# A change to a kernel

A Trainium2 kernel in raw Bass. Each change is traced through the code before it is run; then its result is given, and at the end why.

## The inputs

From the reference program:

~~~python
kernel_name = 'mk_decoder_preln_d1_seqx_r4_c10cc1'
~~~

The reference program's inputs, by name, type and shape:

~~~text
x: float32 [2, 512, 1024]
pos_BxS: int32 [2, 512]
ctx_1024: float32 [2, 1024, 256]
L0_attn_q_weight: float32 [1024, 1024]
L0_attn_q_scale: float32 [1024]
L0_attn_k_weight: float32 [256, 1024]
L0_attn_k_scale: float32 [256]
L0_attn_v_weight: float32 [256, 1024]
L0_attn_v_scale: float32 [256]
L0_attn_o_weight: float32 [1024, 1024]
L0_attn_o_scale: float32 [1024]
L0_xattn_attn_read_w: float32 [256, 3, 4]
L0_xattn_attn_read_g: float32 [768]
L0_xattn_attn_read_b: float32 [768]
L0_xattn_qkv_w: float32 [3, 256, 256]
L0_xattn_attn_wod_w: float32 [264, 256]
L0_xattn_attn_wab_w: float32 [112, 256]
L0_xattn_attn_wab_b: float32 [112]
L0_xattn_attn_du_w: float32 [256, 8]
L0_xattn_attn_du_b: float32 [256]
L0_xattn_mlp_read_w: float32 [256, 2, 4]
L0_xattn_mlp_read_g: float32 [512]
L0_xattn_mlp_read_b: float32 [512]
L0_xattn_mlp_wod_w: float32 [264, 1024]
L0_xattn_mlp_wab_w: float32 [112, 1024]
L0_xattn_mlp_wab_b: float32 [112]
L0_xattn_mlp_du_w: float32 [256, 8]
L0_xattn_mlp_du_b: float32 [256]
L0_ffn_gate: float32 [8, 16]
L0_ffn_kernel: float32 [1024, 1024]
L0_ffn_bias: float32 [1024]
L0_ffn_lora_A: float32 [16, 32, 1024]
L0_ffn_lora_B: float32 [16, 1024, 32]
L0_ffn_lora_A_shared: float32 [32, 1024]
L0_ffn_lora_B_shared: float32 [1024, 32]
~~~

## The kernel

This version passes the check below. Parts that the changes do not touch are left out, as marked.

~~~python
from contextlib import ExitStack
import numpy as np
import concourse.bass as bass
from concourse import mybir
F32 = mybir.dt.float32
F32R = mybir.dt.float32r
F16 = mybir.dt.float16
BF16 = mybir.dt.bfloat16
I32 = mybir.dt.int32
ALU = mybir.AluOpType
ACT = mybir.ActivationFunctionType
AX_X = mybir.AxisListType.X
ds = bass.ds
P = 128
B, S, D = 2, 512, 1024
T = B * S
NT = T // P
KC = D // P
QT = S // P
# ... lines 20 to 23 left out
QKV = D + 2 * KVD
A_SCALE = float(1.0 / np.sqrt(A_HD))
A_MAX = 3 * A_HD
A_ROWS = A_MAX + 2
# ... lines 28 to 34 stand in the diff
V_GAIN = 4.0
H, C, RH = 256, 4, 16
HS, DR, M = H // RH, 8, 1024
X_NH = 16
X_HD = H // X_NH
HALF = X_HD // 2
HC = P // C
NQ = 4
X_QUADS = X_NH // NQ
XI = X_QUADS * B
X_MAX = 3 * X_HD
X_ROWS = X_MAX + 2
X_LEAD = 12
X_SCORE_TILES = [(j + 2 * half, qt) for j in range(2) for half, qt in ((0, 0), (1, 3), (0, 3), (1, 0), (0, 1), (1, 2), (0, 2), (1, 1))]
X_PROB_TILES = [(kt, j + 2 * half) for kts in ((0, 3), (1, 2)) for j in range(2) for half, kt in ((1, kts[0]), (0, kts[1]), (1, kts[1]), (0, kts[0]))]
X_SCALE = float(1.0 / np.sqrt(X_HD))
N_A = (C - 1) * RH
N_AB = 2 * N_A + RH
N_Z = H + N_A
N_W = H + N_AB + DR
# ... lines 55 to 79 left out
def build_program(nc, d, out):
    ctx = ExitStack()
    with ctx:
        def sb(name, shape, dt=F32):
            return ctx.enter_context(nc.sbuf_tensor(name, shape, dt))
# ... lines 85 to 88 left out
        psum = ctx.enter_context(nc.psum_tensor("psum", [P, 8, 512], F32))
        cols = sb("cols", [P, N_COLS])
        rows = sb("rows", [P, N_ROWS])
        ident = sb("ident", [P, P])
        minus_half = sb("minus_half", [P, 4])
# ... lines 94 to 98 left out
        trig = sb("trig", [P, 3, NT, HALF])
# ... lines 100 to 105 left out
        x1 = region_x[:, :].rearrange("p (t n) -> p t n", t=NT)
        attT_hi, attT_lo = (region_a[:, n * KC * T // 2:(n + 1) * KC * T // 2].bitcast(F16).rearrange("p (i s) -> p i s", s=S) for n in range(2))
        o_in_hi, o_in_lo = (x.rearrange("p (c b) s -> p c (b s)", b=B) for x in (attT_hi, attT_lo))
        kern = region_a[:, :].bitcast(F16).rearrange("p (w c n) -> p w c n", w=2, c=KC)
# ... lines 110 to 117 left out
        x_in = region_p[:, 0:2 * D].rearrange("p (u n) -> p u n", u=2)
# ... lines 119 to 123 left out
        ang = region_p[:, _o:_o + NT * HALF].rearrange("p (t f) -> p t f", f=HALF)
        _o += NT * HALF
        trig_n, trig_r = (region_p[:, _o + n * 2 * NT * HALF:_o + (n + 1) * 2 * NT * HALF].rearrange("p (k t f) -> p k t f", k=2, f=HALF)
                          for n in range(2))
        ops = sb("ops", [P, 2 * XI * 2 * S], F16)
        qa_op = [ops[:, u * A_REP * S:(u + 1) * A_REP * S].rearrange("p (j n) -> p j n", j=A_REP) for u in range(OPS)]
        k_ops = ops[:, OPS * A_REP * S:OPS * (A_REP + 1) * S]
        k_op = [k_ops[:, u * S:(u + 1) * S] for u in range(OPS)]
        hi_st = sb("hi_st", [P, S], F16)
        lo_st = sb("lo_st", [P, S], F16)
# ... lines 134 to 139 stand in the diff
        mv = sb("mv", [P, 2, 2])
        ve = sb("ve", [P, 2, 1])
        rstd = sb("rstd", [P, 2, 1])
        v_all = sb("v_all", [P, NT, KVD])
        v_heads = v_all[:].rearrange("p a b -> p (a b)").rearrange("p (g t e) -> p g t e", g=A_KV, e=A_HD)
        v_steps = v_all[:].rearrange("p a b -> p (a b)").rearrange("p (i n) -> p i n", n=QT * A_HD)
        v_g = sb("v_g", [P, 3, QT, A_HD])
        mean_w = v_g[:].rearrange("p b t e -> p (b t e)")[:, 0:P]
        m_neg = sb("m_neg", [P, 3, 16])
# ... lines 149 to 154 stand in the diff
        wqkv = region_w[:, _o:_o + 6 * H].rearrange("p (s n) -> p s n", s=6)
        lora_bt = region_w[:, _o:_o + D]
        lora_at = region_w[:, _o + D:_o + D + KC * R2].bitcast(F16).rearrange("p (c w r) -> p c w r", c=KC, w=2)
        y0 = region_p[:, 2 * D:3 * D]
        h_st = region_p[:, 3 * D:4 * D]
        yn = sb("yn", [P, 3 * H])
        hT = v_all[:].rearrange("p t n -> p (t n)")[:, 0:D].rearrange("p (c n) -> p c n", c=KC)
        pair_sum = region_p[:, :].rearrange("p (b j n) -> p b j n", b=2, j=A_REP)
        prob_x = [region_p[:, 0:NQ * S], region_p[:, NQ * S:NQ * (2 * S - P)], region_w[:, 0:NQ * 2 * P], region_p[:, NQ * (2 * S - P):]]
        prob_x = [prob_x[k].rearrange("p (j n) -> p j n", j=NQ) for k in range(QT)]
        xo_sb = [v_all[:].rearrange("p t n -> p (t n)")[:, n * S:(n + 1) * S] for n in range(2)]
# ... lines 166 to 169 left out
        ynT = sb("ynT", [P, 6, P])
        den_inv, den_sel, spread = ynT[:, 0, :], ynT[:, 1, :].rearrange("p (k e) -> p k e", k=QT), ynT[:, 2:, :]
        x_mask = v_g[:].rearrange("p b t e -> p (b t e)")[:, 0:S // 2].bitcast(BF16)
        x_masked = [c_o[:, 0:S], c_o[:, S:2 * S], region_w[:, NQ * 2 * P:3 * S]]
        rot = yn[:, 0:2 * H]
        rope_a = yn[:, 2 * H:3 * H]
        mvs = sb("mvs", [P, 2 * NT])
        ves = sb("ves", [P, 1])
        rstds = sb("rstds", [P, NT])
        st3 = sb("st3", [P, 3, 2, 6])
        mv3 = sb("mv3", [P, 3, 2])
        ve3 = sb("ve3", [P, 3])
        rs3 = sb("rs3", [P, 3])
# ... lines 183 to 195 left out
        with nc.sbuf_tensor("sign_o_all", [P, KC, D], F16) as sign_o:
# ... lines 197 to 199 left out
        qx_op, kx_op = ([ops[:, (n * XI + u) * 2 * S:(n * XI + u + 1) * 2 * S].rearrange("p (j n) -> p j n", j=2) for u in range(XI)] for n in range(2))
        write1 = region_s[:, 0:2 * N_W].rearrange("p (k n) -> p k n", k=2)
        write2 = region_s[:, 2 * N_W:10 * N_W].rearrange("p (k n) -> p k n", k=KC)
# ... lines 203 to 205 left out
        lora_as = ynT[:].rearrange("p c n -> p (c n)")[:, 0:KC * RANK].rearrange("p (c r) -> p c r", c=KC)
        w_st = region_w[:, 3 * S:4 * S]
        w_hi, w_lo = (region_w[:, 4 * S + n * S // 2:4 * S + (n + 1) * S // 2].bitcast(F16) for n in range(2))
        lora_a = kv_in.rearrange("p c n -> p (c n)").rearrange("p (k n) -> p k n", k=R4)
        lora_b = ops[:, 0:R4 * 2 * D].bitcast(F32).rearrange("p (k n) -> p k n", k=R4)
        gate, gate_s = (region_w[:, 2 * D + n * NT * R8:2 * D + (n + 1) * NT * R8] for n in range(2))
        a_hi, a_lo = (region_p[:, n * D:(n + 1) * D].bitcast(F16).rearrange("p (b c r) -> p b c r", b=NT, c=KC) for n in range(2))
        b_eff = ops[:, OPS * A_REP * S:OPS * A_REP * S + 4 * D].bitcast(F32).rearrange("p (m n) -> p m n", m=2)
        def wait_apart(eng, *waits):
            waits = [(semaphore, eng.to_reg(value)) for semaphore, value in waits]
            eng.wait_ge(s_const, 48)
            for semaphore, value in waits:
# ... lines 218 to 223 stand in the diff
        def wait_weights(eng, c, o=False):
            eng.wait_ge(w_loaded[c % 2], 16 * (c // 2 + 1) + (0 if c % 2 else 32) + (64 if o else 0))
        def run_rounds(eng, round_):
            round_(0, 0, True, False, False, False)
            round_(1, 1, True, True, False, False)
            round_(2, 0, True, True, True, False)
            with eng.Fori(0, (NT - 4) // 2) as it:
                for u in (1, 0):
                    round_(it * 2 + 4 - u, u, True, True, True, True)
# ... lines 233 to 235 left out
        a_scr = scratch("a_scr", [2, NT, P, KC * RANK], F16)
        kern_scr = scratch("kern_scr", [2, P, 2 * KC, S], F16)
# ... lines 238 to 245 left out
        x_slot = [sem(f"x_slot{u}_loaded") for u in range(4)]
        w_loaded = [sem(f"w_loaded{u}") for u in range(2)]
        signs_done, abs_summed = sem("signs_done"), sem("abs_summed")
        made = sem("constants_made")
# ... lines 250 to 264 left out
        o_copied, den_rec, att_ready, att_hi_ready, att_lo_ready = sem("o_copied"), sem("den_rec"), sem("att_ready"), sem("att_hi_ready"), sem("att_lo_ready")
        lora_loaded, lora_mm, lora_ready, lora_stored = sem("lora_loaded"), sem("lora_mm"), sem("lora_ready"), sem("lora_stored")
        xw_loaded = sem("xw_loaded")
        op_mm, y0_ready, x1_ready = sem("op_mm"), sem("y0_ready"), sem("x1_ready")
        l_step, l_rstd, h_ready = sem("l_step"), sem("l_rstd"), sem("h_ready")
        hT_mm, hT_ready, y_mm = sem("hT_mm"), sem("hT_ready"), sem("y_mm")
        y_step, y_rstd, yn_ready = sem("y_step"), sem("y_rstd"), sem("yn_ready")
        ynT_mm, ynT_ready, qkv_mm = sem("ynT_mm"), sem("ynT_ready"), sem("qkv_mm")
        rope_step, vx_ready, rT_mm, r_hi, r_lo, qk_stored = (sem(n) for n in (
            "rope_step", "vx_ready", "rT_mm", "r_hi", "r_lo", "qk_stored"))
        xq_loaded = [sem(f"xq_loaded{u}") for u in range(4)]
        xm_loaded = sem("xm_loaded")
        xs_mm, xs_max, xmT_done, xm_hi, xm_lo = sem("xs_mm"), sem("xs_max"), sem("xmT_done"), sem("xm_hi"), sem("xm_lo")
# ... lines 278 to 280 left out
        w2_loaded, kern_loaded, lo_loaded = sem("w2_loaded"), sem("kern_loaded"), sem("lo_loaded")
        y_loaded, yT_ready = [sem(f"y_loaded{u}") for u in range(2)], sem("yT_ready")
        w_moved, w_hi_ready, w_lo_ready = sem("w_moved"), sem("w_hi_ready"), sem("w_lo_ready")
# ... lines 284 to 294 left out
        def _(sp):
            def load_x(i):
                sp.dma_start(x_a[:, i, :], d["x"][i * P:(i + 1) * P, :]).then_inc(x_slot[i % 4], 16)
# ... lines 298 to 375 left out
            sp.sem_inc(st_mm, 48)
# ... lines 377 to 381 left out
            sp.wait_ge(made, 5)
# ... lines 383 to 388 left out
            load_kern(0)
            for i in range(Q_EARLY, NI):
                store_q(i)
                if i == Q_EARLY + 5:
# ... lines 393 to 399 stand in the diff
            def store_kern(i):
                wait_apart(sp, (w_lo_ready, i + 1))
                for n, part in enumerate((w_hi, w_lo)):
                    sp.dma_start(kern_scr[n, :, ds(i, 1), :], part.unsqueeze(1)).then_inc(w_moved, 16)
# ... lines 404 to 411 left out
            for k in range(2, NI - 2):
# ... lines 413 to 416 left out
                if k % 3 == 0:
                    sp.dma_start(ctx_parts[:, k // 3 - 1, :], d["ctx"].rearrange("p w k n -> p (w k) n")[:, k // 3 - 1, :]).then_inc(xw_loaded, 16)
            sp.dma_start(wqkv, d["wqkv"].rearrange("p o k n -> p (o k) n")).then_inc(xw_loaded, 16)
# ... lines 420 to 423 left out
            sp.dma_start(read1, d["read1"]).then_inc(xw_loaded, 16)
            sp.wait_ge(den_done, 2 * NI + 2)
            load_x(0, 0)
            load_x(1, 1)
            load_max(NI - 1)
            store_kern(NI - 1)
            def store_qk(i):
                sp.wait_ge(r_hi, i + 1)
                sp.wait_ge(r_lo, i + 2)
                for side, slots in enumerate(((hi_st, hi_st, lo_st), (hi_st, lo_st, hi_st))):
                    for c, src in enumerate(slots):
                        for m in range(2):
                            at = (2 * side + m) * P
                            sp.dma_start(qk_scr[side, m * 8:(m + 1) * 8, c, :, i * P:(i + 1) * P], src[:, at:at + P]).then_inc(qk_stored, 16)
            def load_heads(i):
                u, b, qd = i % 4, i // X_QUADS, i % X_QUADS
                for side, dst in enumerate((qx_op[i], kx_op[i])):
                    for a in range(2):
# ... lines 442 to 457 stand in the diff
                for r, src in ((X_MAX, m_hi), (X_MAX + 1, m_lo)):
                    sp.dma_start(qx_op[i][r:P:64].rearrange("a j n -> a (j n)"), src[:]).then_inc(xm_loaded, 16)
            def store_y(i):
                u, b, qd = i % 2, i // X_QUADS, i % X_QUADS
                sp.wait_ge(xo_copied, i + 1)
                sp.dma_start(y_scr.rearrange("h e t -> (h e) t")[qd * P:(qd + 1) * P, b * S:(b + 1) * S], xo_sb[u]).then_inc(y_stored[u], 16)
            def by_token(scr, b):
                return scr[:, b * S:(b + 1) * S].rearrange("h (c n) -> h c n", c=P // X_NH)
            def load_sums(b):
                for u in range(2):
                    sp.wait_ge(y_stored[u], 16 * 2 * (b + 1))
                sp.dma_start(x_den[:, b, :], by_token(y_scr[:, X_HD, :], b)).then_inc(xden_moved, 16)
# ... lines 470 to 472 left out
            def load_y(i):
# ... lines 474 to 477 left out
                for k in range(2):
                    sp.dma_start(y_raw[u][:, k, :], y_scr[k * 8:(k + 1) * 8, 0:X_HD, i * P:(i + 1) * P]).then_inc(y_loaded[u], 16)
# ... lines 480 to 517 left out
            sp.sem_inc(f_mm, 1)
# ... lines 519 to 527 left out
                store_out(i)
            sp.wait_ge(out_stored, 16 * NT + 16)
        @block.gpsimd
        def _(pool):
# ... lines 532 to 537 stand in the diff
            def inverse_root(i):
                u = i % 2
                pool.wait_ge(ln_step, 4 * i + 4)
                pool.tensor_tensor(rstd[:, u, :], ve[:, u, :], minus_half[:, 0:1], ALU.pow).then_inc(ln_rstd, 1)
            pool.wait_ge(made, 4)
# ... lines 543 to 546 left out
            pool.memset(k_ops[A_MAX:A_ROWS, :].bitcast(F32), ONES).then_inc(made, 1)
            pool.wait_ge(made, 5)
            def values(i):
                if not (isinstance(i, int) and i < 3):
                    pool.wait_ge(pv_done, 4 * i - 4)
                pool.tensor_copy(v_g[:, i % 3].rearrange("p t e -> p (t e)").unsqueeze(1), v_steps[:, ds(i, 1), :]).then_inc(vg_ready, 1)
            def pair(i, n):
                pool.wait_ge(p_ready, 16 * i + 8 * n + 11)
                pool.wait_ge(den_done, 2 * i + n + 1)
                pool.tensor_tensor(pair_sum[:, n], prob_a[:, 2 * n], prob_a[:, 2 * n + 1], ALU.add).then_inc(pair_ready, 1)
            def split(i):
                pool.wait_ge(att_hi_ready, i + 1)
                pool.tensor_tensor(attT_lo[:, ds(i, 1), :], att.unsqueeze(1), attT_hi[:, ds(i, 1), :], ALU.subtract).then_inc(att_lo_ready, 1)
            def step(k, done=3, last=False):
                if not last:
                    values(k + 1)
                if done > 0:
                    pair(k - 1, 1)
                if done > 1:
# ... lines 566 to 571 stand in the diff
                pool.memset(den_sel[:, n, n * A_HD // QT:(n + 1) * A_HD // QT], 1.0).then_inc(made, 1)
                pool.tensor_copy(spread[:, n, :].rearrange("p (j e) -> p j e", j=A_REP),
                                 ident[:, n * A_HD // QT:P:A_HD].unsqueeze(2).broadcast_to([P, A_REP, A_HD])).then_inc(made, 1)
            pool.sem_inc(att_lo_ready, 1)
            pool.sem_inc(att_ready, 1)
            pool.sem_inc(den_done, 2)
# ... lines 578 to 586 left out
            step(NI - 2)
            step(NI - 1, last=True)
            pair(NI - 1, 1)
# ... lines 590 to 616 stand in the diff
                    pool.wait_ge(xp_ready, 16 * i + n + 1)
                    pool.affine_select(out=prob_x[kt][:, j, 0:P], in_=prob_x[kt][:, j, 0:P], compare_op=ALU.is_ge, fill=0.0, base=0,
                                       pattern=[[1, P]], channel_multiplier=-1).then_inc(xp_masked, 1)
                if i == 3:
# ... lines 621 to 627 stand in the diff
                if i > 0:
                    pool.wait_ge(W["w_mm"][0], i)
                pool.tensor_tensor(yT, y_raw[u], y_inv[u], ALU.mult).then_inc(yT_ready, 1)
            def write(k, i, h):
# ... lines 632 to 634 left out
                pool.tensor_tensor(a3, sp_b[:, 0:H].rearrange("p (s r) -> p s r", s=HS).unsqueeze(3).broadcast_to([P, HS, RH, C - 1]),
                                   sp_b[:, H:].rearrange("p (r c) -> p r c", r=RH).unsqueeze(1).broadcast_to([P, HS, RH, C - 1]),
                                   ALU.mult).then_inc(W["da_ready"][k], 1)
                pool.wait_ge(W["abar_ready"][k], i + 1)
                pool.tensor_tensor(h_a.rearrange("p (s r c) -> p s r c", s=HS, r=RH), h3[:, :, :, 0:C - 1], a3,
                                   ALU.mult).then_inc(W["ha_ready"][k], 1)
            def round_(i, u, first, second, dense, done):
                if first:
# ... lines 643 to 646 left out
                    pool.tensor_tensor(rs3[:, 0:2], ve3[:, 0:2], minus_half[:, 0:2], ALU.pow).then_inc(y2_rstd, 1)
# ... lines 648 to 655 left out
        def _(act):
# ... lines 657 to 743 left out
            def kern_hi(i):
                act.wait_ge(w_moved, 48 * i + 16)
                act.activation(w_hi, w_st, ACT.Copy, scale=F_GAIN).then_inc(w_hi_ready, 1)
            def step(k, done=3, last=False):
                for n in range(16):
# ... lines 749 to 755 left out
                    if n == 9 and not last:
# ... lines 757 to 762 left out
            step(NI - 1, last=True)
            att_hi(NI - 2)
            copy_values(NI - 1)
            att_hi(NI - 1)
# ... lines 767 to 810 stand in the diff
                        act.wait_ge(xpv_done, 2 * i - 1 + n // 8)
                    act.wait_ge(xst_mm, 16 * i + n + 1)
                    act.activation(prob_x[kt][:, j, :], psum[:, 4 + (16 * i + n) % 3, 0:S - kt * P], ACT.Exp, scale=X_SCALE).then_inc(xp_ready, 1)
                    if n == 5 and i > 0:
                        x_copy_out(i - 1)
                    if n == 8 and i + 1 < XI:
                        x_max_hi(i + 1)
            x_copy_out(XI - 1)
            def low_first(i):
                act.wait_ge(W["w_mm"][0], i + 1)
                act.activation(low[0], psum[0:DR, 1, 0:P], ACT.Copy).then_inc(W["low_ready"][0], 1)
            def low_second(i):
                act.wait_ge(W["w_mm"][1], 2 * i + 1)
                act.activation(low_in, psum[:, 2, H + N_AB:N_W], ACT.Copy).then_inc(W["low_ready"][1], 1)
            def low_turned(i):
                act.wait_ge(W["w_mm"][1], 2 * i + 2)
                act.activation(low[1], psum[0:DR, 3, 0:P], ACT.Copy).then_inc(W["low_ready"][1], 1)
# ... lines 828 to 879 left out
        def _(dve):
# ... lines 881 to 1069 left out
            def split_lo(i):
                dve.wait_ge(att_hi_ready, i + 1)
                dve.tensor_tensor(attT_lo[:, i, :], att, attT_hi[:, i, :], ALU.subtract).then_inc(att_lo_ready, 1)
            normalise(NI - 2)
            split_lo(NI - 2)
            invert(NI - 1)
# ... lines 1076 to 1109 stand in the diff
                dve.tensor_scalar(ve3[:], mv3[:, :, 1], LN_EPS, None, ALU.add).then_inc(y_step, 1)
                dve.wait_ge(y_rstd, i + 1)
                dve.wait_ge(rT_mm, i + 1)
                for o in range(3):
                    for h in range(2):
                        dve.tensor_scalar(yn[:, o * H + h * P:o * H + (h + 1) * P].rearrange("p (c n) -> p c n", c=4), y[h][:, :, o, :],
# ... lines 1116 to 1126 stand in the diff
                    dve.tensor_tensor(other, qk[:, :, 1 - e, :], angle(0 if e else 2), ALU.mult).then_inc(rope_step, 1)
                    dve.wait_ge(rope_step, 6 * i + 9 + 2 * e)
                    dve.tensor_tensor(to[:, :, e, :], to[:, :, e, :], other, ALU.add).then_inc(rope_step, 1)
# ... lines 1130 to 1153 stand in the diff
                dve.tensor_tensor(m_lo[:], psum[0:16, 3, 0:P], m_hi[:], ALU.subtract).then_inc(xm_lo, 1)
# ... lines 1155 to 1175 stand in the diff
                    k, m = i + 1 + (n + X_LEAD) // 16, (n + X_LEAD) % 16
                    if k < XI:
                        x_maximum(k, m)
                    if n == 8 and i + 1 < XI:
                        x_max_lo(i + 1)
                    if n == 12 and i == 5:
                        x_invert(0)
            def write_begin(k, i):
# ... lines 1184 to 1187 left out
                dve.tensor_tensor(z_b[:, 0:H], psum[:, bank + 1, H:2 * H], rows[:, slice(*ROWS[f"du{k + 1}"])], ALU.add).then_inc(w["z_ready"], 1)
                dve.tensor_tensor(z_b[:, H:], psum[:, bank, H:N_Z], wab[:, 0:N_A], ALU.add).then_inc(w["z_ready"], 1)
                dve.tensor_tensor(ab_b, psum[:, bank, N_Z:H + N_AB], wab[:, N_A:], ALU.add).then_inc(w["z_ready"], 1)
                dve.wait_ge(w["z_ready"], (4 - k) * i + 4 - k)
                dve.scalar_tensor_tensor(e_b, z_b, -1.0, z_b, ALU.mult, ALU.max).then_inc(w["az_ready"], 1)
# ... lines 1193 to 1304 left out
        def _(pe):
# ... lines 1306 to 1430 left out
            def values(i, kt, last=False):
# ... lines 1432 to 1437 left out
                for j in range(A_REP):
                    mm = pe.matmul(psum[j * 32:(j + 1) * 32, 6, :], v_g[:, i % 3, kt, :], prob_a[:, kt, j, :], start=(kt == 0), stop=(kt == QT - 1))
                mm.then_inc(pv_done, 1)
            def denominators(i, n):
# ... lines 1442 to 1444 left out
                for q in range(QT):
                    for j in range(A_REP):
                        mm = pe.matmul(psum[j * 32:(j + 1) * 32, 7, 0:P], den_sel[:, q, :], pair_sum[:, n, j, q * P:(q + 1) * P],
                                       start=(n == 0 and q == 0), stop=(n == 1 and q == QT - 1))
                mm.then_inc(den_done, 1)
            def spread_inverse(i):
                pe.wait_ge(den_rec, i + 1)
                for q in range(QT):
                    mm = pe.matmul(psum[:, 7, q * P:(q + 1) * P], spread[:, q, :], den_inv, start=True, stop=True)
# ... lines 1454 to 1483 left out
            def out_proj(i, h, begin=0, end=2 * KC):
                if begin == 0:
                    pe.wait_ge(y0_ready, 2 * i + 1 + h)
                for n in range(begin, end):
                    mm = pe.matmul(psum[:, h, :], (o_in_hi, o_in_lo)[n % 2][:, n // 2, ds(i * P, P)], sign_o[:, n // 2, h * 512:(h + 1) * 512],
                                   start=(n == 0), stop=(n == 2 * KC - 1))
                if end == 2 * KC:
                    mm.then_inc(op_mm, 1)
            def turn(bank, src, n, done):
                for c in range(n):
                    mm = pe.transpose(psum[:, bank + c // 4, (c % 4) * P:(c % 4 + 1) * P], src[:, c * P:(c + 1) * P], ident[:])
                mm.then_inc(done, 1)
            denominators(NI - 1, 0)
            pe.wait_ge(att_hi_ready, NI - 1)
            pe.wait_ge(att_lo_ready, NI)
            pe.sem_inc(y0_ready, 2)
            out_proj(0, 0)
# ... lines 1501 to 1577 stand in the diff
                          qx_op[i][at:at + X_ROWS, j % 2, kt * P:], start=True, stop=True).then_inc(xst_mm, 1)
            def x_sums(i, half):
                pe.wait_ge(xp_masked, 16 * i + 8 * half + 8)
                if half == 0 and i > 0:
                    pe.wait_ge(xo_copied, i)
                b, qd = i // X_QUADS, i % X_QUADS
                for kt in ((0, 3), (1, 2))[half]:
                    for j in range(NQ):
                        h = (qd * NQ + j) * 32
# ... lines 1587 to 1602 stand in the diff
                    if n % 2 == 1:
                        x_shifted(i, n)
                    if k < XI:
                        x_score(k, m)
                    if n % 2 == 0:
                        x_shifted(i, n)
                    if n == 7 and i + 1 < XI:
                        x_turn_max(i + 1)
# ... lines 1611 to 1614 left out
            x_sums(XI - 1, 1)
            def products_1():
                for c in range(2):
                    pe.matmul(psum[:, 0, 0:H + N_AB], yT[:, c, :], write1[:, c, 0:H + N_AB], start=(c == 0), stop=(c == 1))
                for c in range(2):
                    mm = pe.matmul(psum[0:DR, 1, 0:P], write1[:, c, H + N_AB:], yT[:, c, :], start=(c == 0), stop=(c == 1))
                mm.then_inc(W["w_mm"][0], 1)
            def products_2(part):
                for c in part:
                    mm = pe.matmul(psum[:, 2, 0:N_W], mlpT[:, c, :], write2[:, c, :], start=(c == 0), stop=(c == KC - 1))
# ... lines 1625 to 1639 left out
            def round_(i, u, first, second, dense, done):
# ... lines 1641 to 1666 left out
                if dense:
                    dense_hi(0, range(KC))
                    pe.wait_ge(fT_lo_ready, 2 * i - 2)
                    for c in range(KC):
                        mm = pe.matmul(psum[0:R2, 5, 0:P], lora_at[:, c, 0, :], fT_lo[:, c, :], start=False, stop=(c == KC - 1))
# ... lines 1672 to 1678 left out
                if first:
                    pe.wait_ge(h2T_ready, 2 * i + 2)
                    for c in range(KC):
                        mm = pe.matmul(psum[:, 6, c * 2 * HC:(c + 1) * 2 * HC], hT[:, c, :], read2[:, c, :], start=True, stop=True)
# ... lines 1683 to 1691 left out
                if first:
                    pe.wait_ge(y2T_ready, 4 * i + 4)
                    for n, bank in ((0, 0), (1, 6)):
                        for f in range(KC):
                            for k in range(2):
                                mm = pe.matmul(psum[:, bank + f // 4, (f % 4) * P:(f % 4 + 1) * P], ctx_w[:, n, k, f * P:(f + 1) * P], ynT[:, 2 * n + k, :],
                                               start=(k == 0), stop=(k == 1))
                        mm.then_inc(gu_mm, 1)
                if dense:
                    dense_lo(1, range(5, KC))
                    for h in range(2):
                        mm = pe.matmul(psum[:, 4 + h, :], axT, lora_bt[0:R2 + 1, h * 512:(h + 1) * 512], start=False, stop=True)
                    mm.then_inc(f_mm, 1)
# ... lines 1705 to 1711 stand in the diff
            run_rounds(pe, round_)
def kernel(**inputs):
    import concourse.bacc as bacc
# ... lines 1715 to 1721 left out
    return r.results[0]["out"].reshape(B, S, D)
# ... lines 1723 to 1763 left out
~~~

## The check

Each version is built for the chip and then run in the instruction-level simulator with its race detector on. The run must end, and the outputs must be finite and agree with the reference within bounds. A version can fail by a data race, a semaphore race, a deadlock, NaN or inf, wrong values, a read of memory that it has not written, or a refusal by the build. The simulator fills memory that was never written with NaN and refuses most reads of bytes that still belong to an earlier tile. The race detector takes semaphore waits and drains, with what follows from them, as order. Queue order serves between TensorE's matmuls and transposes, except in the row-tile case below; on another engine it does not order a compute instruction's write after an earlier compute instruction's read, whatever the distance. It also counts as data races, when nothing orders them, two engines on one PSUM bank and 32-partition quadrant, reads included; two matmuls from different row tiles of one tiling mode into one bank and quadrant; and two Pool instructions in which different Q7 cores both read or both write the same 16 partitions, the cores being counted from each operand's start partition. A wait on an engine's compute instruction covers its earlier compute instructions. Most reads of SBUF or PSUM bytes last written under another tensor's name are refused, padding included.

## Change 1, to the kernel above

~~~diff
--- before.py
+++ after.py
@@ -28,7 +28,7 @@
 NI = A_KV * B
 Q_BANKS = (0, 4, 5, 7)
 Q_EARLY = NI // 2
-OP_HT, OP_YN = 8, 15
+OP_ROT = 4
 LEAD = 10
 OPS = 6
 ONES = float(np.full(2, 1, np.float16).view(np.float32)[0])
@@ -134,6 +134,7 @@
         stage = [(hi_st[:], lo_st[:])] + [(qa_op[4 + n // 2][:, n % 2 * 2, :], qa_op[4 + n // 2][:, n % 2 * 2 + 1, :]) for n in range(3)]
         stage_late = [tuple(region_a[:, at + n * S // 2:at + (n + 1) * S // 2].bitcast(F16) for n in range(2))
                       for at in (2 * D, 3 * D, 6 * D, 7 * D)]
+        ones = sb("ones", [P, P], F16)
         m_hi = sb("m_hi", [16, P], F16)
         m_lo = sb("m_lo", [16, P], F16)
         st = sb("st", [P, 2, 2, 6])
@@ -149,6 +150,7 @@
         o_sb, den_sb, att = (region_w[:, n * S:(n + 1) * S] for n in range(3))
         v_x = region_w[:, 3 * S:3 * S + NT * 2 * H].rearrange("p (t n) -> p t n", t=NT)
         _o = 3 * S + NT * 2 * H
+        v_ones = v_x.rearrange("p t (h e) -> p t h e", e=32)[:, :, :, X_HD:]
         ctx_parts = region_w[:, _o:_o + 4 * M].rearrange("p (w n) -> p w n", w=4)
         ctx_w = region_w[:, _o:_o + 4 * M].rearrange("p (w k n) -> p w k n", w=2, k=2)
         _o += 4 * M
@@ -218,6 +220,9 @@
                 eng.wait_ge(semaphore, value)
         def stage_q(i):
             return stage[i % 4] if i < Q_EARLY else stage_late[i % 4]
+        def x_score_bank(i, m):
+            return m % 2 if i == 0 else (16 * i + m) % 3
+        X_FILL = {5: ((), (), range(0, 2)), 6: (range(2, 3), range(3, 4), range(4, 10)), 7: (range(10, 11), range(11, 12), range(12, 16))}
         def early_scores(i, half):
             n = 4 * (i - Q_EARLY) + 2 * half
             return range(n, min(n + 2, 16 + LEAD))
@@ -393,7 +398,7 @@
                     load_max(0)
                 store_adapters(i - Q_EARLY)
             def load_x(i, u):
-                sp.dma_start(x_in[:, u, :], d["x"][ds(i * P, P), :] if not isinstance(i, int) else d["x"][i * P:(i + 1) * P, :]).then_inc(x_slot[u], 16)
+                sp.dma_start(x_in[:, u, :], d["x"][i * P:(i + 1) * P, :]).then_inc(x_slot[u], 16)
             for u in range(4):
                 sp.wait_ge(staged_out[u], K_STORED + 32 * NI // 4)
             sp.wait_ge(c_ready, 6 + 2 * R4)
@@ -442,16 +447,21 @@
                         h = qd * NQ + 2 * a
                         sp.dma_start(dst[64 * a:64 * a + X_MAX],
                                      qk_scr[side, h:h + 2, :, :, b * S:(b + 1) * S].rearrange("j c d n -> (c d) j n")).then_inc(xq_loaded[u], 16)
+            for i in range(2, 4):
+                sp.wait_ge(x1_ready, i - 1)
+                load_x(i, i % 2)
             for i in range(NT - 1):
-                if i + 2 < NT:
-                    sp.wait_ge(x1_ready, i + 1)
-                    load_x(i + 2, i % 2)
-                store_qk(i)
                 if i == NT // 2:
-                    sp.wait_ge(made, 17)
                     sp.wait_ge(qk_stored, 192 * (NT // 2) + 192)
                 if i >= NT // 2:
                     load_heads(i - NT // 2)
+                store_qk(i)
+                if i + 4 < NT:
+                    sp.wait_ge(x1_ready, i + 3)
+                    load_x(i + 4, i % 2)
+                if i == 0:
+                    for a in (0, 64):
+                        sp.dma_start(ops[a + X_MAX:a + X_ROWS, XI * 2 * S:], ones[:]).then_inc(xm_loaded, 16)
             def load_max(i):
                 sp.wait_ge(xm_hi, i + 1)
                 sp.wait_ge(xm_lo, i + 1)
@@ -532,6 +542,7 @@
             pool.memset(ident[:], 0.0).then_inc(made, 1)
             pool.memset(mean_w, 1.0 / D).then_inc(made, 1)
             pool.memset(minus_half[:], -0.5).then_inc(made, 1)
+            pool.memset(ones[:].bitcast(F32), ONES)
             pool.wait_ge(made, 1)
             pool.affine_select(out=ident[:], in_=ident[:], compare_op=ALU.not_equal, fill=1.0, base=0,
                                pattern=[[-1, P]], channel_multiplier=1).then_inc(made, 1)
@@ -566,6 +577,7 @@
                     split(k - 2)
                 pair(k, 0)
             pool.wait_ge(qk_lo, NI + 4)
+            pool.memset(v_ones[:, 2:], 1.0)
             pool.memset(den_sel, 0.0).then_inc(made, 1)
             pool.wait_ge(made, 6)
             for n in range(QT):
@@ -590,27 +602,31 @@
             pool.wait_ge(att_lo_ready, NI + 1)
             pool.wait_ge(pv_done, 4 + QT * NI)
             pool.wait_ge(w_moved, 48 * NI)
-            pool.memset(v_x, 1.0).then_inc(made, 1)
-            for i in range(NT):
+            pool.memset(v_ones[:, 0:2], 1.0).then_inc(made, 1)
+            def norm_root(i):
                 pool.wait_ge(l_step, 5 * i + 5)
                 pool.tensor_tensor(rstds[:, i:i + 1], ves[:], minus_half[:, 0:1], ALU.pow).then_inc(l_rstd, 1)
-                if i == 1:
-                    pool.wait_ge(l_rstd, 2)
-                    for r in (32, 96):
-                        pool.memset(ops[r:r + 32, XI * 2 * S:].bitcast(F32), ONES).then_inc(made, 1)
-                    pool.wait_ge(made, 17)
+            def read_root(i):
+                pool.wait_ge(y_step, 10 * i + 10)
+                pool.tensor_tensor(rs3[:], ve3[:], minus_half[:, 0:3], ALU.pow).then_inc(y_rstd, 1)
+            norm_root(0)
+            norm_root(1)
+            for i in range(NT):
+                read_root(i)
+                if i == 0:
+                    pool.wait_ge(y_rstd, 1)
                     pool.memset(x_mask, 0.0).then_inc(made, 1)
-                    pool.wait_ge(made, 18)
+                    pool.wait_ge(made, 16)
                     pool.affine_select(out=x_mask[:, S - P:], in_=x_mask[:, S - P:], compare_op=ALU.is_ge, fill=-1e30, base=0,
                                        pattern=[[-1, P]], channel_multiplier=1).then_inc(made, 1)
-                pool.wait_ge(y_step, 10 * i + 10)
-                pool.tensor_tensor(rs3[:], ve3[:], minus_half[:, 0:3], ALU.pow).then_inc(y_rstd, 1)
+                if i + 2 < NT:
+                    norm_root(i + 2)
             def split_shared():
                 pool.wait_ge(xw_loaded, 16 * 7)
                 pool.tensor_scalar(lora_as, lora_as, F_GAIN, None, ALU.mult).then_inc(made, 1)
-                pool.wait_ge(made, 20)
+                pool.wait_ge(made, 18)
                 pool.tensor_copy(lora_at[:, :, 0, RANK:], lora_as).then_inc(made, 1)
-                pool.wait_ge(made, 21)
+                pool.wait_ge(made, 19)
                 pool.tensor_tensor(lora_at[:, :, 1, RANK:], lora_as, lora_at[:, :, 0, RANK:], ALU.subtract).then_inc(made, 1)
             for i in range(XI):
                 for n, (kt, j) in enumerate(X_PROB_TILES):
@@ -621,7 +637,7 @@
                     split_shared()
             pool.wait_ge(xp_masked, 16 * XI)
             pool.memset(axT[R2:R2 + 1, :], F_GAIN).then_inc(made, 1)
-            pool.wait_ge(made, 23)
+            pool.wait_ge(made, 21)
             def attended(i):
                 u = i % 2
                 pool.wait_ge(y_loaded[u], 64 * (i // 2 + 1))
@@ -767,44 +783,48 @@
             act.wait_ge(made, 15)
             g0, b0 = COLS["g1"][0], COLS["b1"][0]
             act.sem_inc(qk_stored, 192)
+            def x_max_hi(i):
+                act.wait_ge(xmT_done, i + 1)
+                if i > 0:
+                    act.wait_ge(xm_loaded, 32 * i + 32)
+                act.activation(m_hi[:], psum[0:16, 3, 0:P], ACT.Copy).then_inc(xm_hi, 1)
             def rotated_hi(i):
                 act.wait_ge(rT_mm, i + 2)
                 act.wait_ge(qk_stored, 192 * i + 192)
-                act.activation(hi_st[:], psum[:, 6, :], ACT.Copy).then_inc(r_hi, 1)
-            def x_round(i, first=False):
+                act.activation(hi_st[:], psum[:, 6 if i == NT - 1 else 2, :], ACT.Copy).then_inc(r_hi, 1)
+            def copy_turned(i):
                 act.wait_ge(hT_mm, i + 1)
                 for h in range(2):
                     act.activation(hT[:, 4 * h:4 * h + 4, :], psum[:, 2 + h, :].rearrange("p (c n) -> p c n", c=4), ACT.Copy).then_inc(hT_ready, 1)
-                if not first:
+            def load_later():
+                act.wait_ge(op_mm, 2 * NT)
+                act.dma_start(write1, d["write1"]).then_inc(w2_loaded, 16)
+                act.dma_start(write2, d["write2"]).then_inc(w2_loaded, 16)
+                act.wait_ge(w_moved, 48 * NI)
+                act.dma_start(kern.rearrange("p w c n -> p w (c n)"), kern_scr.rearrange("w p c n -> p w (c n)")).then_inc(kern_loaded, 16)
+            copy_turned(0)
+            for i in range(NT):
+                if i > 0:
                     rotated_hi(i - 1)
                 act.wait_ge(ynT_mm, i + 1)
                 for n in range(6):
                     act.activation(ynT[:, n, :], psum[:, 6 + n // 4, (n % 4) * P:(n % 4 + 1) * P], ACT.Identity,
                                    scale=cols[:, g0 + n:g0 + n + 1], bias=cols[:, b0 + n:b0 + n + 1]).then_inc(ynT_ready, 1)
+                if i + 1 < NT:
+                    copy_turned(i + 1)
+                else:
+                    x_max_hi(0)
                 act.wait_ge(qkv_mm, i + 1)
-                act.activation(v_x[:, ds(i, 1), :].rearrange("p o (h e) -> p (o h) e", e=32)[:, :, 0:X_HD],
-                               psum[:, 5, 0:H].rearrange("p (h e) -> p h e", e=X_HD), ACT.Copy).then_inc(vx_ready, 1)
-            x_round(0, first=True)
-            with act.Fori(1, NT - 1) as i:
-                x_round(i)
-            act.wait_ge(op_mm, 2 * NT)
-            act.dma_start(write1, d["write1"]).then_inc(w2_loaded, 16)
-            act.dma_start(write2, d["write2"]).then_inc(w2_loaded, 16)
-            act.wait_ge(w_moved, 48 * NI)
-            act.dma_start(kern.rearrange("p w c n -> p w (c n)"), kern_scr.rearrange("w p c n -> p w (c n)")).then_inc(kern_loaded, 16)
-            x_round(NT - 1)
+                act.activation(v_x[:, i, :].rearrange("p (h e) -> p h e", e=32)[:, :, 0:X_HD],
+                               psum[:, 7, 0:H].rearrange("p (h e) -> p h e", e=X_HD), ACT.Copy).then_inc(vx_ready, 1)
+                if i == NT - 2:
+                    load_later()
             rotated_hi(NT - 1)
-            def x_max_hi(i):
-                act.wait_ge(xmT_done, i + 1)
-                if i > 0:
-                    act.wait_ge(xm_loaded, 32 * i)
-                act.activation(m_hi[:], psum[0:16, 3, 0:P], ACT.Copy).then_inc(xm_hi, 1)
             def x_copy_out(i):
                 act.wait_ge(xpv_done, 2 * i + 2)
                 if i >= 2:
                     act.wait_ge(y_stored[i % 2], 16 * (i // 2))
                 act.activation(xo_sb[i % 2], psum[:, 7, :], ACT.Copy).then_inc(xo_copied, 1)
-            x_max_hi(0)
             for i in range(XI):
                 for n, (kt, j) in enumerate(X_PROB_TILES):
                     if i > 0 and n % 8 == 0:
@@ -1076,34 +1096,34 @@
             normalise(NI - 1)
             split_lo(NI - 1)
             dve.wait_ge(trig_done, 4)
-            def residual(i, u, use, h_done):
+            def residual(i):
+                u = i % 2
                 for h in range(2):
                     dve.wait_ge(op_mm, 2 * i + h + 1)
-                    if h == 0 and h_done is not None:
-                        dve.wait_ge(hT_mm, h_done)
                     dve.scalar_tensor_tensor(y0[:, h * 512:(h + 1) * 512], psum[:, h, :], 1.0 / V_GAIN, c_o[:, h * 512:(h + 1) * 512],
                                              ALU.mult, ALU.mult).then_inc(y0_ready, 1)
                 dve.wait_ge(y0_ready, 2 * i + 4)
-                dve.wait_ge(x_slot[u], 32 + 16 * use)
-                dve.tensor_tensor(x1[:, ds(i, 1), :], y0.unsqueeze(1), x_in[:, u:u + 1, :], ALU.add).then_inc(x1_ready, 1)
-                wait_apart(dve, (x1_ready, i + 1))
+                dve.wait_ge(x_slot[u], 48 + 16 * (i // 2))
+                dve.tensor_tensor(x1[:, i, :], y0, x_in[:, u, :], ALU.add).then_inc(x1_ready, 1)
+                dve.wait_ge(x1_ready, i + 1)
                 for h in range(2):
-                    dve.bn_stats(st[:, 0, h, :], x1[:, ds(i, 1), h * 512:(h + 1) * 512]).then_inc(l_step, 1)
-                wait_apart(dve, (l_step, 5 * i + 2))
+                    dve.bn_stats(st[:, 0, h, :], x1[:, i, h * 512:(h + 1) * 512]).then_inc(l_step, 1)
+                dve.wait_ge(l_step, 5 * i + 2)
                 dve.bn_aggr(mv[:, 0, :], st[:, 0]).then_inc(l_step, 1)
                 dve.wait_ge(l_step, 5 * i + 3)
-                dve.tensor_copy(mvs[:, ds(2 * i, 2)], mv[:, 0, :]).then_inc(l_step, 1)
+                dve.tensor_copy(mvs[:, 2 * i:2 * i + 2], mv[:, 0, :]).then_inc(l_step, 1)
                 dve.tensor_scalar(ves[:], mv[:, 0, 1:2], LN_EPS, None, ALU.add).then_inc(l_step, 1)
                 dve.wait_ge(l_rstd, i + 1)
-                dve.tensor_scalar(h_st, x1[:, ds(i, 1), :].rearrange("p o n -> p (o n)"), mvs[:, ds(2 * i, 1)], rstds[:, ds(i, 1)],
-                                  ALU.subtract, ALU.mult).then_inc(h_ready, 1)
+                if i > 0:
+                    dve.wait_ge(hT_mm, i)
+                dve.tensor_scalar(h_st, x1[:, i, :], mvs[:, 2 * i:2 * i + 1], rstds[:, i:i + 1], ALU.subtract, ALU.mult).then_inc(h_ready, 1)
             def read(i):
                 dve.wait_ge(y_mm, i + 1)
                 y = [psum[:, 4 + h, 0:4 * 3 * HC].rearrange("p (c o n) -> p c o n", c=4, o=3) for h in range(2)]
                 for o in range(3):
                     for h in range(2):
                         dve.bn_stats(st3[:, o, h, :], y[h][:, :, o, :]).then_inc(y_step, 1)
-                wait_apart(dve, (y_step, 10 * i + 6))
+                dve.wait_ge(y_step, 10 * i + 6)
                 for o in range(3):
                     dve.bn_aggr(mv3[:, o, :], st3[:, o]).then_inc(y_step, 1)
                 dve.wait_ge(y_step, 10 * i + 9)
@@ -1116,11 +1136,11 @@
                                           mv3[:, o, 0:1], rs3[:, o:o + 1], ALU.subtract, ALU.mult).then_inc(yn_ready, 1)
             def rope(i):
                 dve.wait_ge(qkv_mm, i + 1)
-                qk = psum[:, 4, :].rearrange("p (h e f) -> p h e f", e=2, f=HALF)
+                qk = psum[:, 6, :].rearrange("p (h e f) -> p h e f", e=2, f=HALF)
                 to = rot.rearrange("p (h e f) -> p h e f", e=2, f=HALF)
                 other = rope_a.rearrange("p (h f) -> p h f", f=HALF)
                 def angle(k):
-                    return trig[:, k, ds(i, 1), :].broadcast_to([P, 2 * X_NH, HALF])
+                    return trig[:, k, i:i + 1, :].broadcast_to([P, 2 * X_NH, HALF])
                 for e in range(2):
                     dve.tensor_tensor(to[:, :, e, :], qk[:, :, e, :], angle(1), ALU.mult).then_inc(rope_step, 1)
                 for e in range(2):
@@ -1130,24 +1150,12 @@
                     dve.wait_ge(rope_step, 6 * i + 10 + 2 * e)
             def split(i):
                 dve.wait_ge(r_hi, i + 1)
-                dve.tensor_tensor(lo_st[:], psum[:, 6, :], hi_st[:], ALU.subtract).then_inc(r_lo, 1)
-            dve.sem_inc(rT_mm, 1)
-            residual(0, 0, 1, None)
-            read(0)
-            residual(1, 1, 1, 1)
-            rope(0)
-            with dve.Fori(0, NT // 2 - 1) as it:
-                for u in range(2):
-                    i = it * 2 + 1 + u
-                    read(i)
-                    split(i - 1)
-                    residual(i + 1, u, it + 2, i + 1)
-                    rope(i)
+                dve.tensor_tensor(lo_st[:], psum[:, 6 if i == NT - 1 else 2, :], hi_st[:], ALU.subtract).then_inc(r_lo, 1)
             def x_maximum(i, m):
                 j, qt = X_SCORE_TILES[m]
                 w = (qt + 1) * P
                 dve.wait_ge(xs_mm, 16 * i + m + 1)
-                dve.tensor_tensor_reduce(x_masked[(16 * i + m) % 3][:, 0:w], psum[:, (16 * i + m) % 3, 0:w], x_mask[:, S - w:], -1.0, 3e38,
+                dve.tensor_tensor_reduce(x_masked[(16 * i + m) % 3][:, 0:w], psum[:, x_score_bank(i, m), 0:w], x_mask[:, S - w:], -1.0, 3e38,
                                          ALU.add, ALU.min, accum_out=m_neg[:, i % 3, 4 * j + qt:4 * j + qt + 1]).then_inc(xs_max, 1)
             def x_max_lo(i):
                 dve.wait_ge(xm_hi, i + 1)
@@ -1155,21 +1163,28 @@
             def x_invert(b):
                 dve.wait_ge(xden_moved, 32 * b + 16)
                 dve.reciprocal(x_den[:, b, :], x_den[:, b, :]).then_inc(xden_rec, 1)
-            dve.wait_ge(made, 19)
-            for m in range(0, 4):
-                x_maximum(0, m)
-            read(NT - 1)
-            split(NT - 2)
-            for m in range(4, 11):
-                x_maximum(0, m)
+            dve.sem_inc(rT_mm, 1)
+            residual(0)
+            residual(1)
+            for i in range(NT):
+                if i > 0:
+                    rope(i - 1)
+                read(i)
+                if i > 0:
+                    split(i - 1)
+                if i + 2 < NT:
+                    residual(i + 2)
+                if i == min(X_FILL):
+                    dve.wait_ge(made, 17)
+                for part in X_FILL.get(i, ()):
+                    for m in part:
+                        x_maximum(0, m)
+            x_max_lo(0)
             rope(NT - 1)
-            for m in range(11, 13):
-                x_maximum(0, m)
+            for m in range(4):
+                x_maximum(1, m)
             split(NT - 1)
-            for m in range(13, 16):
-                x_maximum(0, m)
-            x_max_lo(0)
-            for m in range(X_LEAD):
+            for m in range(4, X_LEAD):
                 x_maximum(1, m)
             for i in range(XI):
                 for n in range(16):
@@ -1501,77 +1516,68 @@
             denominators(NI - 1, 1)
             out_proj(0, 1)
             spread_inverse(NI - 1)
-            pe.wait_ge(att_hi_ready, NI)
-            pe.wait_ge(att_lo_ready, NI + 1)
-            pe.wait_ge(xw_loaded, 16 * 6)
+            def x_turn_max(i):
+                pe.wait_ge(xs_max, 16 * i + 16)
+                if i > 0:
+                    pe.wait_ge(xm_lo, i)
+                pe.transpose(psum[0:16, 3, 0:P], m_neg[:, i % 3, :], ident[:]).then_inc(xmT_done, 1)
             def turn_rotated(i):
                 pe.wait_ge(rope_step, 6 * i + 12)
-                turn(6, rot, 4, rT_mm)
+                turn(6 if i == NT - 1 else 2, rot, 4, rT_mm)
+            def turn_tile(i):
+                pe.wait_ge(h_ready, i + 1)
+                pe.wait_ge(r_lo, i)
+                turn(2, h_st, KC, hT_mm)
             def x_score(i, m):
                 if m == 0:
                     pe.wait_ge(xq_loaded[i % 4], 64 * (i // 4 + 1))
                 j, qt = X_SCORE_TILES[m]
                 at = 64 * (j // 2)
-                if 16 * i + m >= 3:
-                    pe.wait_ge(xs_max, 16 * i + m - 2)
-                pe.matmul(psum[:, (16 * i + m) % 3, 0:(qt + 1) * P], qx_op[i][at:at + X_MAX, j % 2, qt * P:(qt + 1) * P],
+                if (i, m) == (0, 0):
+                    pe.wait_ge(y0_ready, 2 * NT + 2)
+                if i == 0 and m >= 2:
+                    pe.wait_ge(xs_max, m - 1)
+                if i > 0:
+                    pe.wait_ge(xs_max, 16 if i == 1 and m < 3 else 16 * i + m - 2)
+                pe.matmul(psum[:, x_score_bank(i, m), 0:(qt + 1) * P], qx_op[i][at:at + X_MAX, j % 2, qt * P:(qt + 1) * P],
                           kx_op[i][at:at + X_MAX, j % 2, 0:(qt + 1) * P], start=True, stop=True).then_inc(xs_mm, 1)
-            def x_round(i, first=False, last=False):
-                pe.wait_ge(h_ready, i + 1)
-                turn(2, h_st, KC, hT_mm)
-                if not last:
-                    out_proj(i + 1, 0, 0, OP_HT)
-                else:
-                    pe.wait_ge(y0_ready, 2 * NT + 2)
-                    for m in range(0, 2):
-                        x_score(0, m)
+            def x_fill(i, part):
+                for m in X_FILL[i][part] if i in X_FILL else ():
+                    x_score(0, m)
+            def x_round(i):
                 pe.wait_ge(hT_ready, 2 * i + 2)
-                pe.wait_ge(vx_ready, i + 1)
-                pe.wait_ge(rope_step, 6 * i + 6)
                 for c in range(KC):
                     mm = pe.matmul(psum[:, 4 + c // 4, (c % 4) * 3 * HC:(c % 4 + 1) * 3 * HC], hT[:, c, :], read1[:, c, :], start=True, stop=True)
                 mm.then_inc(y_mm, 1)
-                if last:
-                    x_score(0, 2)
-                if not first:
+                x_fill(i, 0)
+                if i + 2 < NT:
+                    out_proj(i + 2, 1, 0, OP_ROT)
+                if i > 0:
                     turn_rotated(i - 1)
-                if not last:
-                    out_proj(i + 1, 0, OP_HT)
-                    out_proj(i + 1, 1, 0, OP_YN)
-                else:
-                    for m in range(3, 6):
-                        x_score(0, m)
+                x_fill(i, 1)
+                if i + 2 < NT:
+                    out_proj(i + 2, 1, OP_ROT)
                 pe.wait_ge(yn_ready, 6 * i + 6)
-                pe.wait_ge(r_lo, i + 1)
+                pe.wait_ge(vx_ready, i + 1)
                 turn(6, yn, 6, ynT_mm)
-                if not last:
-                    out_proj(i + 1, 1, OP_YN)
-                else:
-                    for m in range(6, 11):
-                        x_score(0, m)
+                if i + 1 < NT:
+                    turn_tile(i + 1)
+                if i + 3 < NT:
+                    out_proj(i + 3, 0)
+                x_fill(i, 2)
+                if i == NT - 1:
+                    x_turn_max(0)
                 pe.wait_ge(ynT_ready, 6 * i + 6)
                 for o in range(3):
                     for k in range(2):
-                        mm = pe.matmul(psum[:, 4 + o // 2, (o % 2) * H:(o % 2 + 1) * H], ynT[:, 2 * o + k, :], wqkv[:, 2 * o + k, :],
+                        mm = pe.matmul(psum[:, 6 + o // 2, (o % 2) * H:(o % 2 + 1) * H], ynT[:, 2 * o + k, :], wqkv[:, 2 * o + k, :],
                                        start=(k == 0), stop=(k == 1))
                 mm.then_inc(qkv_mm, 1)
-            pe.sem_inc(vx_ready, 1)
-            pe.sem_inc(rope_step, 6)
-            pe.sem_inc(r_lo, 1)
-            x_round(0, first=True)
-            with pe.Fori(1, NT - 1) as i:
-                x_round(i)
-            x_round(NT - 1, last=True)
-            def x_turn_max(i):
-                pe.wait_ge(xs_max, 16 * i + 16)
-                if i > 0:
-                    pe.wait_ge(xm_lo, i)
-                pe.transpose(psum[0:16, 3, 0:P], m_neg[:, i % 3, :], ident[:]).then_inc(xmT_done, 1)
             def x_shifted(i, n):
                 kt, j = X_PROB_TILES[n]
                 at = 64 * (j // 2)
                 if n == 0:
-                    pe.wait_ge(xm_loaded, 32 * (i + 1))
+                    pe.wait_ge(xm_loaded, 32 * (i + 2))
                 if 16 * i + n >= 3:
                     pe.wait_ge(xp_ready, 16 * i + n - 2)
                 pe.matmul(psum[:, 4 + (16 * i + n) % 3, 0:S - kt * P], kx_op[i][at:at + X_ROWS, j % 2, kt * P:(kt + 1) * P],
@@ -1587,16 +1593,27 @@
                         mm = pe.matmul(psum[j * 32:(j + 1) * 32, 7, kt * P:], v_x[:, b * QT + kt, h:h + 32], prob_x[kt][:, j, :],
                                        start=(kt == 0), stop=(kt == 2), skip_group_check=True)
                 mm.then_inc(xpv_done, 1)
-            for m in range(11, 13):
-                x_score(0, m)
+            pe.sem_inc(vx_ready, 1)
+            pe.sem_inc(rope_step, 6)
+            pe.sem_inc(r_lo, 1)
+            for h in range(2):
+                out_proj(1, h)
+            turn_tile(0)
+            out_proj(2, 0)
+            pe.wait_ge(att_hi_ready, NI)
+            pe.wait_ge(att_lo_ready, NI + 1)
+            pe.wait_ge(xw_loaded, 16 * 6)
+            for i in range(NT):
+                x_round(i)
+            for m in range(4):
+                if m == 0:
+                    pe.wait_ge(r_lo, NT)
+                x_score(1, m)
             turn_rotated(NT - 1)
-            for m in range(13, 16):
-                x_score(0, m)
-            x_turn_max(0)
+            for m in range(4, X_LEAD):
+                x_score(1, m)
             pe.wait_ge(r_lo, NT + 1)
             pe.wait_ge(vx_ready, NT + 1)
-            for m in range(X_LEAD):
-                x_score(1, m)
             for i in range(XI):
                 for n in range(16):
                     k, m = i + 1 + (n + X_LEAD) // 16, (n + X_LEAD) % 16
@@ -1705,7 +1722,7 @@
             pe.wait_ge(xo_copied, XI)
             pe.wait_ge(w2_loaded, 16 * 7)
             pe.wait_ge(kern_loaded, 16 * 3)
-            pe.wait_ge(made, 23)
+            pe.wait_ge(made, 21)
             pe.sem_inc(mlp_ready, 2)
             pe.sem_inc(W["hn_ready"][1], 2)
             pe.sem_inc(out_ready, 1)
~~~

### Trace

**Step 1. Inventory, in diff order.**
- Constants: OP_HT/OP_YN become OP_ROT = 4.
- New SBUF tensor `ones` [128,128] F16 (256 B per partition); view `v_ones` of `v_x`.
- `x_score_bank`: unit 0 uses m % 2, later units mod 3. `X_FILL` spreads 16 scores over rounds 5, 6, 7.
- SP: loads of x moved, `load_heads` before `store_qk`, ones rows by DMA on `xm_loaded`, wait on made 17 removed.
- Pool: memset of `ones`, `v_ones` in two parts, norm/read roots reordered, `made` renumbered.
- ACT: loop unrolled, `copy_turned(i+1)` early, v read from bank 7, rotated from bank 2 (6 last), `xm_loaded` +32.
- DVE: residual two tiles ahead, rope from bank 6, x_maximum interleaved.
- PE: reordered rounds, qkv in banks 6/7, rotation in bank 2.
- Tail: made 21.

**Step 2. `made` renumbered.** Pool gives 5 up to the `k_ops` memset, 6 for `den_sel`, 8 more = 14, `v_ones[:, 0:2]` = 15, `x_mask` 16, its select 17, `split_shared` 18, 19, 20, `axT` 21. Waits: Pool 16, 18, 19, 21; DVE 17; PE 21; ACT 15. All agree.

**Step 3. Is `ones` written before SP reads it?** Its memset has no increment, but the later `k_ops` memset carries made 5, and SP has `sp.wait_ge(made, 5)`; that covers earlier Pool instructions. The bitcast gives [128,64] F32 of the ONES pattern. The DMA destination is [2, 8192] and the source 128 × 128, both 16384 elements; `load_max` likewise pairs [2,1024] with [16,128], so the mismatch of shape is accepted by the builder.

**Step 4. Rows 48, 49, 112, 113 of the k half of `ops`.** The write follows `store_qk(0)`, hence r_lo 2, hence all attention reads by PE. `load_heads` writes rows 0..47 and 64..111, and `load_max` writes the q half: disjoint. x_shifted reads 50 rows, all written. Counting `xm_loaded`: ones 32, each `load_max` 32. `x_max_hi(i)` needs 32i+32 (maxima through i-1) and x_shifted 32(i+2) (through i). Both exact.

**Step 5. x loads.** `x_slot[u]` target 48 + 16*(i//2): tiles 0, 2 give 48, 64, matching the old 32 + 16*use. load_x(4) waits x1_ready 3, so residual(2) has read slot 0. load_x(5) follows store_qk(1), needing r_lo 3 from split(1) in DVE trip 2; residual(5) is in trip 3. No cycle.

**Step 6. PE prologue moved above the waits on att_hi NI.** out_proj(1) and (2,0) touch tokens below 512, batch 0, whose last step is NI-2; `att_hi_ready` NI-1 and `att_lo_ready` NI (one of it a seed) were waited. out_proj(1,0) needs y0_ready 3, residual(0). out_proj(2,0) needs 5, residual(1) half 0. turn_tile(0) waits h_ready 1, which follows DVE's split_lo(NI-1), itself after ACT's last att_hi; banks 2, 3 are free.

**Step 7. Banks 4/5.** Removed waits: vx_ready and rope_step. qkv no longer lives there. The next y matmul only has to follow read(i-1), closed by `pe.wait_ge(yn_ready, 6 * i + 6)` in the previous round.

**Step 8. Banks 6/7.** turn(6, yn) of round i could hit rope(i-1) or the v copy. DVE runs rope(i-1) before read(i), so yn_ready covers it; vx_ready i+1 (seed 1) covers v copy i-1. qkv overwrites after ynT_ready 6i+6. Rope reads bank 6 while ACT reads bank 7, so there is no collision.

**Step 9. Bank 2.** turn_rotated(i-1) follows hT_ready 2i+2, so copy_turned(i) has read banks 2/3. turn_tile(i+1) waits r_lo i+1, which with the seed means split(i-1), itself behind r_hi. x_score(1,1) enters bank 2 after r_lo NT = 8, split(6). turn_rotated(7) goes to bank 6 after rope_step 54. x_shifted uses bank 6 only after r_lo NT+1.

**Step 10. Buffers yn, h_st, hT.** read(i) rewrites yn after rT_mm i+1 (seed 1), so rotation i-1 was turned; rope(i-1) writes yn after qkv_mm i. h_st is rewritten after hT_mm i. copy_turned(i+1) writes hT after hT_mm i+2, issued behind the y matmuls of round i. mv3 is rewritten after y_mm i+1, which follows PE's wait on yn_ready 6i. Each wait closes its own buffer.

**Step 11. Deadlock trace.**
- Round 0: y_mm 1; out_proj(2,1) needs y0_ready 6 (residual 1); read(0); turn_tile(1); out_proj(3,0) needs 7, residual(2) half 0, which needs op_mm 5, already given.
- Middle, round 3: out_proj(5,1) needs y0_ready 12, residual(4), DVE trip 2; turn_rotated(2) needs rope(2), and qkv_mm 3 came in round 2; out_proj(6,0) needs residual(5), after split(2), after ACT's rotated_hi(2). Progress holds.
- Round 5: score 0 needs y0_ready 18, residual(7), in DVE trip 5 with op_mm 16 given earlier that round.
- Round 6: scores 2, 3 need xs_max 1, 2 from trip 5; scores 4 to 9 interleave with maxima 2 to 9.
- Round 7: scores 10, 11 need 9, 10 from trip 6; the rest follow split(6). x_turn_max(0) needs 16, then ACT x_max_hi(0), then DVE x_max_lo(0).
- Tail: score (1,6) needs 20, maxima 0..3; (1,7) needs 21, after split(7), whose rotation was issued. Pool order norm 0, 1, read 0, norm 2... matches DVE.

**Step 12. Scores in banks 0/1.** Score m waits xs_max m-1, maximum m-2, the previous user of that bank, which also orders the differing row tiles. Unit 1's first three wait 16. x_maximum m rewrites the junk buffer of m-3, ordered by the same chain. c_o's last read is covered by DVE's y0_ready 18 wait. x_mask is complete at made 17.

**Step 13. SP heads.** qk_stored 960 = seed 192 + four stores of 192, now awaited before store 4 is issued, so the count cannot be filled by a later store. load_heads(0) precedes round 5's score.

**Step 14. Early `v_ones[:, 2:]`.** It writes columns 2560..5632 of region_w. w_st/w_hi/w_lo hold 1536..2560 and stay for `[:, 0:2]` after w_moved. att, o_sb and den_sb end at 1536. gate starts at 2048 with a width on omitted lines, and earlier uses of region_w are omitted too; the preceding qk_lo NI+4 wait stands late in the projection. That stays open. ACT's halves are disjoint, and PE's reads follow later Pool increments through xp_masked.

**Step 15. load_later.** It still waits op_mm 16 (round 5) before overwriting the sign and attention regions.

**Step 16. Weighing.** No printed line yields a fault. The riskiest new access is the early ones fill of `v_x` tiles 2..7, closed as far as visible by `pool.wait_ge(qk_lo, NI + 4)`; next is bank 2, closed by r_lo in `turn_tile`. The forecast is a pass, with a race at the early fill as the main alternative.

Verdict before the run: it passes the check (chance of passing: 77 in 100).

### Result

The version passed the check. It also gave the right result on a Trainium2 chip.

## Why change 1 passed

A near version deadlocked:

~~~text
DeadlockException: Deadlock detected!
simulate(): machine quiescent with 16 timeline(s) still parked — deadlock:
  core 0 I-1084: parked on SemWait { wait: SyncWait { sync_type: semaphore, id: 166, ant_name: Some("y_step"), wait_mode: sem_ge_imm, wait_value: Some(10), wait_reg: None }, receive_overhead_ns: 35 }
  core 0 I-2476: parked on SemWait { wait: SyncWait { sync_type: semaphore, id: 169, ant_name: Some("ynT_mm"), wait_mode: sem_ge_imm, wait_value: Some(1), wait_reg: None }, receive_overhead_ns: 8 }
[cut]
~~~

From that version to this one:

~~~diff
--- before.py
+++ after.py
@@ -1167,5 +1167,4 @@
             residual(0)
             residual(1)
-            dve.wait_ge(made, 17)
             for i in range(NT):
                 if i > 0:
@@ -1176,4 +1175,6 @@
                 if i + 2 < NT:
                     residual(i + 2)
+                if i == min(X_FILL):
+                    dve.wait_ge(made, 17)
                 for part in X_FILL.get(i, ()):
                     for m in part:
~~~

The easy place to break is DVE's wait for the causal mask. `x_maximum` reads `x_mask`, which is finished only at made 17. The Pool code raises made 16 and 17 after `read_root(0)`. That call waits for `y_step` 10, and the ten increments come from DVE's own `read(0)`: six `bn_stats`, three `bn_aggr` and one `tensor_scalar`.

In the passing version the wait sits under `if i == min(X_FILL):`, so DVE reaches it in trip 5, after `read(0)` and just before the first maximum. By then the Pool can have passed `read_root(0)` and made the mask.

The near version has `dve.wait_ge(made, 17)` before the loop. DVE then needs made 17 before `read(0)`, while the Pool needs `read(0)` before made 17. The message shows a wait on `y_step` with value 10, which fits `pool.wait_ge(y_step, 10 * i + 10)` at i = 0. It also shows `ynT_mm` with value 1, which fits ACT in its first trip: PE turns `yn` only after `yn_ready`, also from `read(0)`. DVE's own parked wait is not in the printed part, but it follows from the code: the Pool at `y_step` 10 is past `norm_root(1)` and ACT at `ynT_mm` 1 is past `copy_turned(0)`, so nothing in `residual(1)` holds DVE, and the moved wait is all that stands before `read(0)`, whose y matmuls PE can issue. The two versions differ only in where that wait stands. The deciding rule comes from the code: an engine's stream stops at an unmet wait.

The trace in hindsight. The forecast was right. Steps 2 and 12 got the count: mask written at 16, select at 17, "x_mask is complete at made 17". Step 11 came nearest to the real risk with "Pool order norm 0, 1, read 0, norm 2... matches DVE", but it never set made 17 against `y_step` 10, the cycle the near version fell into. The riskiest place it named was the early `v_ones[:, 2:]` fill. Step 14 left that open because the other users of `region_w` are on left-out lines; the result settles that no race or wrong value was found there. Step 3 took the unequal shapes of the `ones` DMA on the pattern of `load_max`; the build accepted them.

To carry over. When a wait on one engine is hoisted or sunk across a loop, list what the signalling engine itself must receive before that increment, and check that the waiting engine issues it ahead of the wait; here made 17 stands behind `y_step` 10 from DVE's own `read(0)`.
